# A change to a kernel

A Trainium2 kernel in Tile for eight cores. Each change is traced through the code before it is run; then its result is given, and at the end why.

## The reference

~~~python
import numpy as np
import jax
import jax.numpy as jnp
def _softmax(x, axis=-1):
    return jax.nn.softmax(x, axis=axis)
def _gelu(x):
    return jax.nn.gelu(x, approximate=True)
def _silu(x):
    return jax.nn.silu(x)
def _sigmoid(x):
    return jax.nn.sigmoid(x)
def _layernorm(x, axis=-1, eps=1e-5):
    m = jnp.mean(x, axis=axis, keepdims=True)
    v = jnp.var(x, axis=axis, keepdims=True)
    return (x - m) / jnp.sqrt(v + eps)
def _scatter_add(tgt, idx, src, axis=0):
    return tgt.at[idx].add(src)
def _segment_sum(src, seg, n):
    return jax.ops.segment_sum(src, seg, n)
kernel_name = 'mk_conv_preact_d1_conv_nhwc192_6e5b9d'
def setup_float32(seed: int = 0):
    np.random.seed(seed)
    _w = jnp.asarray
    def _rec_inputs():
        import jax
        import jax.numpy as jnp
        _gk = jax.random.key(0)
        x = -4.65e-05 + 0.9999 * jax.random.normal(jax.random.fold_in(_gk, 1), (4, 256, 256, 192), jnp.float32)
        return x
    x = _rec_inputs()
    def _L0_conv_setup():
        import jax, jax.numpy as jnp
        import numpy as np
        WS = 8
        DR = 2
        HD = 32
        NHEAD = 6
        C = 192
        SHIFT = WS // 2
        DP = WS // DR
        NQ = WS * WS
        NK = DP * DP
        def _rel_index():
            coords = np.array([[i, j] for i in range(WS) for j in range(WS)])
            idx = coords[:, None, :] - coords[None, :, :] + WS - 1
            idx = idx[:, :WS * WS // DR // DR, :]
            return idx
        def _shift_mask(nh, nw):
            p, r, s = (WS, DR, WS - SHIFT)
            m = np.zeros((nh, nw, p, p, p // r, p // r), dtype=bool)
            m[-1, :, :s, :, s // r:, :] = True
            m[-1, :, s:, :, :s // r, :] = True
            m[:, -1, :, :s, :, s // r:] = True
            m[:, -1, :, s:, :, :s // r] = True
            return m.reshape(1, 1, nh * nw, p * p, (p // r) ** 2)
        key = jax.random.key(0)
        ks = jax.random.split(key, 10)
        d = {}
        d['x'] = jax.random.normal(ks[0], (4, 256, 256, C), dtype=jnp.float32)
        sc = C ** (-0.5)
        d['Wq'] = jax.random.normal(ks[1], (C, C), dtype=jnp.float32) * sc
        d['bq'] = jax.random.normal(ks[2], (C,), dtype=jnp.float32) * 0.01
        d['Wk'] = jax.random.normal(ks[3], (C, C), dtype=jnp.float32) * sc
        d['bk'] = jax.random.normal(ks[4], (C,), dtype=jnp.float32) * 0.01
        d['Wv'] = jax.random.normal(ks[5], (C, C), dtype=jnp.float32) * sc
        d['bv'] = jax.random.normal(ks[6], (C,), dtype=jnp.float32) * 0.01
        d['Wo'] = jax.random.normal(ks[7], (C, C), dtype=jnp.float32) * sc
        d['bo'] = jax.random.normal(ks[8], (C,), dtype=jnp.float32) * 0.01
        d['rel_table'] = jax.random.normal(ks[9], (NHEAD, 2 * WS - 1, 2 * WS - 1), dtype=jnp.float32) * 0.02
        return d
    _L0_conv_all = _L0_conv_setup()
    _L0_conv_in = {k: v for k, v in _L0_conv_all.items() if k in ('Wq', 'bq', 'Wk', 'bk', 'Wv', 'bv', 'Wo', 'bo', 'rel_table', )}
    del _L0_conv_all
    return {
        "x": x,
        "L0_conv_Wq": _L0_conv_in["Wq"],
        "L0_conv_bq": _L0_conv_in["bq"],
        "L0_conv_Wk": _L0_conv_in["Wk"],
        "L0_conv_bk": _L0_conv_in["bk"],
        "L0_conv_Wv": _L0_conv_in["Wv"],
        "L0_conv_bv": _L0_conv_in["bv"],
        "L0_conv_Wo": _L0_conv_in["Wo"],
        "L0_conv_bo": _L0_conv_in["bo"],
        "L0_conv_rel_table": _L0_conv_in["rel_table"],
    }
def reference_float32(x, L0_conv_Wq, L0_conv_bq, L0_conv_Wk, L0_conv_bk, L0_conv_Wv, L0_conv_bv, L0_conv_Wo, L0_conv_bo, L0_conv_rel_table):
    import jax
    import jax.numpy as jnp
    def _L0_conv_ref(x, Wq, bq, Wk, bk, Wv, bv, Wo, bo, rel_table):
        import jax, jax.numpy as jnp
        import numpy as np
        WS = 8
        DR = 2
        HD = 32
        NHEAD = 6
        C = 192
        SHIFT = WS // 2
        DP = WS // DR
        NQ = WS * WS
        NK = DP * DP
        def _rel_index():
            coords = np.array([[i, j] for i in range(WS) for j in range(WS)])
            idx = coords[:, None, :] - coords[None, :, :] + WS - 1
            idx = idx[:, :WS * WS // DR // DR, :]
            return idx
        def _shift_mask(nh, nw):
            p, r, s = (WS, DR, WS - SHIFT)
            m = np.zeros((nh, nw, p, p, p // r, p // r), dtype=bool)
            m[-1, :, :s, :, s // r:, :] = True
            m[-1, :, s:, :, :s // r, :] = True
            m[:, -1, :, :s, :, s // r:] = True
            m[:, -1, :, s:, :, :s // r] = True
            return m.reshape(1, 1, nh * nw, p * p, (p // r) ** 2)
        b, H, W, c = x.shape
        nh, nw = (H // WS, W // WS)
        x = jnp.roll(x, (-SHIFT, -SHIFT), axis=(1, 2))
        xw = x.reshape(b, nh, WS, nw, WS, c).transpose(0, 1, 3, 2, 4, 5)
        xd = xw.reshape(b, nh, nw, DP, DR, DP, DR, c).max(axis=(4, 6))
        xq = xw.reshape(b, nh * nw, NQ, c)
        xd = xd.reshape(b, nh * nw, NK, c)
        q = (xq @ Wq + bq).reshape(b, nh * nw, NQ, NHEAD, HD).transpose(3, 0, 1, 2, 4)
        k = (xd @ Wk + bk).reshape(b, nh * nw, NK, NHEAD, HD).transpose(3, 0, 1, 2, 4)
        v = (xd @ Wv + bv).reshape(b, nh * nw, NK, NHEAD, HD).transpose(3, 0, 1, 2, 4)
        scale = HD ** (-0.5)
        attn = jnp.einsum('hbwpc,hbwqc->hbwpq', q * scale, k)
        idx = _rel_index()
        bias = rel_table[:, idx[:, :, 0], idx[:, :, 1]]
        attn = attn + bias[:, None, None]
        mask = jnp.asarray(_shift_mask(nh, nw))
        attn = jnp.where(mask, -jnp.inf, attn)
        probs = jax.nn.softmax(attn, axis=-1)
        out = jnp.einsum('hbwpq,hbwqc->hbwpc', probs, v)
        out = out.transpose(1, 2, 3, 0, 4).reshape(b, nh * nw, NQ, NHEAD * HD)
        out = out @ Wo + bo
        out = out.reshape(b, nh, nw, WS, WS, c).transpose(0, 1, 3, 2, 4, 5).reshape(b, H, W, c)
        out = jnp.roll(out, (SHIFT, SHIFT), axis=(1, 2))
        return out
    def _gn(v, G=32, eps=1e-5):
        B_, H_, W_, C_ = v.shape
        g = v.reshape(B_, H_, W_, G, C_ // G)
        m = jnp.mean(g, axis=(1, 2, 4), keepdims=True)
        s = jnp.var(g, axis=(1, 2, 4), keepdims=True)
        return ((g - m) / jnp.sqrt(s + eps)).reshape(v.shape)
    def _ln_c(v, eps=1e-6):
        m = jnp.mean(v, axis=-1, keepdims=True)
        s = jnp.var(v, axis=-1, keepdims=True)
        return (v - m) / jnp.sqrt(s + eps)
    def _ln_t(v, eps=1e-5):
        m = jnp.mean(v, axis=-1, keepdims=True)
        s = jnp.var(v, axis=-1, keepdims=True)
        return (v - m) / jnp.sqrt(s + eps)
    def _to_tokens(v):
        B_, H_, W_, C_ = v.shape
        return v.reshape(B_, H_ * W_, C_)
    def _from_tokens(t, like):
        return t.reshape(like.shape)
    x = x + _L0_conv_ref(_gn(x), L0_conv_Wq, L0_conv_bq, L0_conv_Wk, L0_conv_bk, L0_conv_Wv, L0_conv_bv, L0_conv_Wo, L0_conv_bo, L0_conv_rel_table)
    return x
_drawn_inputs = setup_float32
def setup_float32(seed=0):
    import zlib
    import numpy as np
    out = dict(_drawn_inputs(seed))
    spreads = {}
    factors = {'L0_conv_bq': 54.664,
     'L0_conv_bk': 64.0,
     'L0_conv_bv': 7.232,
     'L0_conv_bo': 7.412,
     'L0_conv_rel_table': 8.0}
    for name, (base, spread) in spreads.items():
        noise = np.random.default_rng([zlib.crc32(name.encode()), seed]).standard_normal(out[name].shape)
        drawn = base * np.exp(spread * noise) if base else spread * noise
        out[name] = jnp.asarray(drawn.astype(out[name].dtype))
    for name, factor in factors.items():
        out[name] = (out[name] * factor).astype(out[name].dtype)
    return out
def setup_inputs():
    return {k: jnp.asarray(v).astype(jnp.bfloat16) for k, v in setup_float32(0).items()}
def reference(**inputs):
    out = reference_float32(**{k: v.astype(jnp.float32) for k, v in inputs.items()})
    return jax.tree.map(lambda v: v.astype(jnp.bfloat16), out)
~~~

## The kernel

This version passes the check below.

~~~python
import ml_dtypes
import numpy as np
from concourse import bass, mybir
from concourse.kernels.custom_comms.operand import get_peer_info
from concourse.libnrt import PhysicalAddress, logical_to_physical_core_id
BF = mybir.dt.bfloat16
F32 = mybir.dt.float32
ET = mybir.EngineType
ACTF = mybir.ActivationFunctionType
ALU = mybir.AluOpType
AX = mybir.AxisListType
NB = 4
LA = 13
XB = 17
GORD = (0, 1, 2, 3, 7, 4, 5, 6)
NG = 32
SCALE = 32.0 ** -0.5
def input_shard_spec():
    return {}
def rank_pa(arm, r):
    return PhysicalAddress.from_phys(logical_to_physical_core_id(arm.logical - arm.logical % 8 + r))
def row_parts(gr):
    if gr < 7:
        return [(32 * gr + 4, 0, 32)]
    return [(228, 0, 28), (0, 28, 4)]
def host_consts():
    bf = ml_dtypes.bfloat16
    c = {}
    p = np.arange(128)
    g = np.arange(32)
    vm = np.zeros((128, 96), np.float32)
    for h in range(3):
        vm[(p % 64) // 16 == h, h * 32:(h + 1) * 32] = 1
    km = np.concatenate([p[:, None] // 32 == np.arange(4)[None], p[:, None] % 64 // 32 == np.arange(2)[None]], 1).astype(np.float32)
    ga = np.zeros((128, 256), np.float32)
    ga[:32, 0:128] = p[None] // 6 == g[:, None]
    ga[:32, 128:256] = (128 + p[None] % 64) // 6 == g[:, None]
    c["f"] = np.concatenate([vm, km, p[:, None] % 32 == 0, ga], 1).astype(np.float32)
    col = np.arange(64)
    sel = np.zeros((128, 8, 64), np.float32)
    for w in range(8):
        sel[((col % 16) // 4) * 32 + w * 4 + col % 4, w, col] = 1
    t = np.arange(64)
    j, i = t // 8, t % 8
    kn = np.arange(16)
    j2, i2 = kn // 4, kn % 4
    mrow = ((i[:, None] < 4) != (i2[None] < 2)) * -1e30
    mcol = ((j[:, None] < 4) != (j2[None] < 2)) * -1e30
    mr = np.tile(mrow, (2, 6))
    mc = np.tile(mcol, (2, 6))
    mr[:64] = 0
    c["b"] = np.concatenate([np.eye(128), np.ones((128, 32)), mr, sel.reshape(128, 512)], 1).astype(bf)
    tab = np.zeros((8, 128, 96), np.float32)
    tab[7] = mc
    c["mcol"] = tab.astype(bf)
    return c
def kernel(tc, ins, outs):
    nc = tc.nc
    out = outs[0]
    x = ins["x"]
    W = {n: ins["L0_conv_W" + n] for n in "qkvo"}
    B = {n: ins["L0_conv_b" + n] for n in "qkvo"}
    rel = ins["L0_conv_rel_table"]
    hc = {k: nc.inline_tensor(v, name="c_" + k) for k, v in host_consts().items()}
    pid = nc.partition_id()
    is0 = pid == 0
    with (
        tc.sbuf_pool(name="const", bufs=1) as cp,
        tc.sbuf_pool(name="x", bufs=XB) as xp,
        tc.sbuf_pool(name="work", bufs=2) as wp,
        tc.psum_pool(name="gram", bufs=1) as gp,
        tc.psum_pool(name="ps", bufs=7) as sp,
    ):
        cb = cp.tile([128, 768], BF, name="cb")
        cf = cp.tile([128, 359], F32, name="cf")
        mcol = cp.tile([128, 96], BF, name="mcol")
        ident, ones, mrow, selw = cb[:, 0:128], cb[:, 128:160], cb[:, 160:256], cb[:, 256:768]
        vmask, kmask, sel4 = cf[:, 0:96], cf[:, 96:102], cf[:, 102:103]
        gTA, gTB = cf[0:32, 103:231], cf[0:32, 231:359]
        qTA = cp.tile([128, 16, 64], BF, name="qTA")
        qTB = cp.tile([128, 8, 64], BF, name="qTB")
        Kbd = cp.tile([128, 6, 256], BF, name="Kbd")
        Vbd = [cp.tile([128, 16, 96], BF, name=f"Vbd{i}") for i in range(2)]
        P = [cp.tile([128, 8, 2, 64], BF, name="P")] * 2
        aT = [cp.tile([97, 2, 1024], BF, name="aT")] * 2
        osb = [cp.tile([128, 1536], BF, name=f"osb{i}") for i in range(2)]
        land = [cp.tile([128, 7, 1536], BF, name=f"land{i}") for i in range(NB)]
        smine = [cp.tile([32, 2], F32, name=f"smine{i}") for i in range(4)]
        sall = [cp.tile([32, 8, 2], F32, name=f"sall{i}") for i in range(4)]
        xdB = [cp.tile([128, 2, 2, 64], BF, name=f"xdB{i}") for i in range(2)]
        half = cp.tile([32, 1], F32, name="half")
        xg = {}
        def load(G, eng, eng2=None, eng3=None):
            eng2, eng3 = eng2 or eng, eng3 or eng
            b, g = divmod(G, 8)
            t = xp.tile([128, 8, 192], BF, name="xg", tag="xg")
            xg[G] = t
            tf = t[:].rearrange("p j c -> p (j c)")
            c0 = pid * 32
            c1 = ((pid + 1) % 8) * 32
            parts = row_parts(GORD[g])
            if len(parts) == 1:
                r0 = parts[0][0]
                xr = x[b].rearrange("h w c -> (h w) c")[bass.ds(c0 + (r0 * 256 + 4), 32 * 256)].rearrange("(h w j) c -> h w j c", h=32, j=8)
                eng.dma_start(out=tf[:, 0:768], in_=xr[:, 0:4, 0:4, :].rearrange("h w j c -> w h (j c)"))
                eng2.dma_start(out=tf[0:96, 768:1536], in_=xr[:, 0:3, 4:8, :].rearrange("h w j c -> w h (j c)"))
                eng3.dma_start(out=tf[96:128, 768:1536], in_=x[b, r0:r0 + 32, bass.ds(c1, 4), :].rearrange("h j c -> h (j c)"))
                return
            for r0, lo, n in parts:
                xr = x[b, r0:r0 + n]
                for w in range(3):
                    (eng, eng2)[w % 2].dma_start(out=tf[w * 32 + lo:w * 32 + lo + n], in_=xr[:, bass.ds(c0 + 4 + 8 * w, 8), :].rearrange("h j c -> h (j c)"))
                eng3.dma_start(out=tf[96 + lo:96 + lo + n, 0:768], in_=xr[:, bass.ds(c0 + 28, 4), :].rearrange("h j c -> h (j c)"))
                eng3.dma_start(out=tf[96 + lo:96 + lo + n, 768:1536], in_=xr[:, bass.ds(c1, 4), :].rearrange("h j c -> h (j c)"))
        wA = cp.tile([128, 640], BF, name="wA")
        wB = cp.tile([128, 640], BF, name="wB")
        woA = cp.tile([97, 192], BF, name="woA")
        woB = cp.tile([96, 192], BF, name="woB")
        braw = cp.tile([128, 6], BF, name="braw")
        brev = cp.tile([64, 6, 16], BF, name="brev")
        with tc.manual_schedule():
            nc.scalar.dma_start(out=cb[:], in_=hc["b"][:, :])
            for G in range(8):
                load(G, nc.sync, nc.sync, nc.gpsimd)
            nc.gpsimd.memset(half[:], -0.5)
            nc.gpsimd.memset(P[0][:, :, :, 48:64], 0.0)
            nc.gpsimd.memset(aT[0][96:97, 0], 1.0)
            for i in range(2):
                nc.gpsimd.memset(xdB[i][:], 0.0)
            nc.gpsimd.dma_start(out=cf[:], in_=hc["f"][:, :])
            for o, n in ((0, "q"), (192, "k"), (448, "v")):
                nc.gpsimd.dma_start(out=wA[:, o:o + 192], in_=W[n][0:128, :])
                for u in range(2):
                    nc.gpsimd.dma_start(out=wB[u * 64:u * 64 + 64, o:o + 192], in_=W[n][128:192, :])
            nc.vector.memset(braw[:], 0.0)
            for k, n in enumerate("qk"):
                nc.gpsimd.dma_start(out=braw[:, 2 * k:2 * k + 1], in_=B[n][0:128].rearrange("(p o) -> p o", o=1), allow_slow_non_contiguous=True)
                for u in range(2):
                    nc.gpsimd.dma_start(out=braw[u * 64:u * 64 + 64, 2 * k + 1:2 * k + 2], in_=B[n][128:192].rearrange("(p o) -> p o", o=1),
                                        allow_slow_non_contiguous=True)
            nc.gpsimd.dma_start(out=braw[0:96, 4:6], in_=B["v"].rearrange("(c p) -> p c", p=96), allow_slow_non_contiguous=True)
            for h in range(6):
                for kk in range(2):
                    nc.sync.dma_start(
                        out=brev[:, h, kk * 8:(kk + 1) * 8],
                        in_=bass.AP(rel[:].tensor, rel[:].offset + h * 225 + (kk + 6) * 15, [[1, 8], [15, 8], [1, 8]]),
                        allow_slow_non_contiguous=True)
            load(8, nc.sync)
            load(9, nc.sync)
            for G in range(10, XB):
                load(G, nc.sync)
            nc.gpsimd.dma_start(out=mcol[:], in_=hc["mcol"][bass.ds(pid, 1)].rearrange("o p f -> (o p) f"))
            nc.gpsimd.dma_start(out=woA[96:97, :], in_=B["o"].rearrange("(o d) -> o d", o=1))
            nc.gpsimd.dma_start(out=woA[0:96, :], in_=W["o"][0:96, :])
            nc.gpsimd.dma_start(out=woB[:], in_=W["o"][96:192, :])
        ball = cp.tile([128, 6], F32, name="ball")
        bias2 = cp.tile([128, 2, 2, 4, 96], BF, name="bias2")
        def late_consts():
            for w in (wA, wB):
                nc.vector.tensor_copy(out=w[:, 384:448], in_=w[:, 320:384])
            nc.vector.tensor_scalar(out=ball[:, 0:2], in0=braw[:, 0:2], scalar1=SCALE, scalar2=None, op0=ALU.mult)
            nc.vector.tensor_copy(out=ball[:, 2:6], in_=braw[:, 2:6])
        def bias_tiles():
            bias = wp.tile([64, 6, 16], BF, name="bias", tag="bias", bufs=1)
            for kn in range(16):
                j2, i2 = divmod(kn, 4)
                kr = 15 - (i2 * 4 + j2)
                nc.scalar.activation(out=bias[:, :, kn:kn + 1], in_=brev[:, :, kr:kr + 1], func=ACTF.Copy)
            return bias
        def bias_done(bias):
            bps = sp.tile([128, 512], F32, name="bps", tag="ps")
            for w2 in range(2):
                nc.tensor.matmul(out=bps[64 * w2:64 * w2 + 64, 0:96], lhsT=ident[0:64, 0:64],
                                 rhs=bias[:].rearrange("p h k -> p (h k)"), start=True, stop=True)
            nc.scalar.activation(out=bias2[:, 0].rearrange("p s a f -> p (s a) f"), in_=bps[:, 0:96].unsqueeze(1).to_broadcast([128, 8, 96]), func=ACTF.Copy)
            nc.gpsimd.tensor_tensor(out=bias2[:, 0, 1, 2:4, :], in0=bias2[:, 0, 1, 2:4, :], in1=mcol[:].unsqueeze(1).to_broadcast([128, 2, 96]), op=ALU.add)
        def wrap_bias():
            nc.gpsimd.tensor_copy(out=bias2[:, 1], in_=bias2[:, 0])
            rb = bias2[:, 1].rearrange("p s (a o) f -> p (s a) o f", o=2)[:, :, 1, :]
            nc.gpsimd.tensor_tensor(out=rb, in0=rb, in1=mrow.unsqueeze(1).to_broadcast([128, 4, 96]), op=ALU.add)
        gram, Wf, bvec, xT, xd = {}, {}, {}, {}, {}
        def bank(name):
            return sp.tile([128, 512], F32, name=name, tag="ps")
        def bankh(name):
            return sp.tile([128, 1024], BF, name=name, tag="ps")
        sqs, fold = {}, {}
        def squares(G, eng=None):
            sqs[G] = wp.tile([128, 1536], BF, name="sq", tag="sq")
            xf = xg[G][:].rearrange("p j c -> p (j c)")
            if eng == "act":
                nc.scalar.activation(out=sqs[G][:], in_=xf, func=ACTF.Square)
                return
            (eng or nc.gpsimd).tensor_tensor(out=sqs[G][:], in0=xf, in1=xf, op=ALU.mult)
        def sums(G):
            b, g = divmod(G, 8)
            if g == 0:
                gram[b] = gp.tile([128, 512], F32, name="gram", tag="gram")
            gm = gram[b]
            sq = sqs[G]
            xf = xg[G][:].rearrange("p j c -> p (j c)")
            for v, (t, c0) in enumerate(((xf, 0), (sq[:], 192))):
                for j in range(8):
                    q = j % 4
                    nc.tensor.matmul(out=gm[q * 32:q * 32 + 32, c0:c0 + 192], lhsT=ones, rhs=t[:, j * 192:(j + 1) * 192],
                                     start=(g == 0 and v == 0 and j < 4), stop=(g == 7 and v == 1 and j >= 4), skip_group_check=True)
        def stats_red(b):
            gm = gram[b]
            red = fold[b] = wp.tile([128, 2, 32], F32, name="red", tag="red")
            nc.vector.tensor_reduce(out=red[:].rearrange("p s g -> p (s g)"), in_=gm[:, 0:384].rearrange("p (g f) -> p g f", f=6),
                                    axis=AX.X, op=ALU.add)
        def stats_send(cc, b):
            red = fold[b]
            ps = bank("ps")
            for v in range(2):
                nc.tensor.matmul(out=ps[0:32, v:v + 1], lhsT=red[:, v, :], rhs=sel4,
                                 start=(v == 0), stop=(v == 1), skip_group_check=True)
            nc.vector.tensor_copy(out=smine[b][:], in_=ps[0:32, 0:2])
            cc.remote_dma_broadcast_einops(sall[b][:], smine[b][:], remote_sem=cc.sems[2 * NB + 1 + b], repeat="R p f -> S p R f")
            cc.wait_inc(cc.sems[2 * NB + 1 + b], 16, acquire=[sall[b][:]])
        def fold1(b):
            n = 6.0 * 65536.0
            mv = wp.tile([32, 2], F32, name="mv", tag="mv")
            nc.vector.tensor_reduce(out=mv[:], in_=sall[b][:].rearrange("p r f -> p f r"), axis=AX.X, op=ALU.add)
            rm = wp.tile([32, 2], F32, name="rm", tag="rm")
            msq = wp.tile([32, 1], F32, name="msq", tag="msq")
            nc.vector.tensor_scalar(out=rm[:, 1:2], in0=mv[:, 0:1], scalar1=-1.0 / n, scalar2=None, op0=ALU.mult)
            nc.vector.tensor_tensor(out=msq[:], in0=rm[:, 1:2], in1=rm[:, 1:2], op=ALU.mult)
            nc.vector.scalar_tensor_tensor(out=msq[:], in0=mv[:, 1:2], scalar=1.0 / n, in1=msq[:], op0=ALU.mult, op1=ALU.subtract)
            nc.vector.tensor_scalar(out=msq[:], in0=msq[:], scalar1=0.0, scalar2=1e-5, op0=ALU.max, op1=ALU.add)
            nc.gpsimd.tensor_tensor(out=rm[:, 0:1], in0=msq[:], in1=half[:], op=ALU.pow)
            fold[b] = rm
        def fold2(b):
            rm = fold[b]
            ps = bank("ps2")
            nc.tensor.matmul(out=ps[:, 0:2], lhsT=gTA, rhs=rm[:], start=True, stop=False, skip_group_check=True)
            nc.tensor.matmul(out=ps[:, 2:4], lhsT=gTB, rhs=rm[:], start=False, stop=True, skip_group_check=True)
            ch = wp.tile([128, 2, 2], F32, name="ch", tag="ch")
            nc.vector.tensor_copy(out=ch[:].rearrange("p k s -> p (k s)"), in_=ps[:, 0:4])
            wf = wp.tile([128, 2, 640], BF, name="wf", tag="wf")
            for k, w in enumerate((wA, wB)):
                nc.vector.tensor_scalar(out=wf[:, k, 0:192], in0=w[:, 0:192], scalar1=ch[:, k, 0:1], scalar2=SCALE, op0=ALU.mult, op1=ALU.mult)
                nc.vector.tensor_scalar(out=wf[:, k, 192:640], in0=w[:, 192:640], scalar1=ch[:, k, 0:1],
                                        scalar2=None, op0=ALU.mult)
            hl = wp.tile([128, 2, 2], BF, name="hl", tag="hl")
            nc.vector.tensor_copy(out=hl[:, :, 0], in_=ch[:, :, 1])
            nc.vector.tensor_tensor(out=hl[:, :, 1], in0=ch[:, :, 1], in1=hl[:, :, 0], op=ALU.subtract)
            nc.vector.tensor_scalar(out=hl[:, 1, :], in0=hl[:, 1, :], scalar1=0.5, scalar2=None, op0=ALU.mult)
            fold[b] = wf, hl
        def fold3(b):
            wf, hl = fold[b]
            pb = bank("pb")
            jobs = [(0, 128, 0, 0)] + [(128, 192, 64 * u, 2) for u in range(2)] + [(192, 320, 0, 4)]
            jobs += [(320, 448, 0, 6), (448, 544, 0, 8), (544, 640, 0, 10)]
            for n, (c0, c1, lo, o) in enumerate(jobs):
                for k in range(2):
                    nc.tensor.matmul(out=pb[lo:lo + c1 - c0, o:o + 2], lhsT=wf[:, k, c0:c1], rhs=hl[:, k, :],
                                     start=(n == 0 and k == 0), stop=(n == len(jobs) - 1 and k == 1), skip_group_check=True)
            bb = wp.tile([128, 6], F32, name="bb", tag="bb")
            bv = wp.tile([128, 6], F32, name="bv", tag="bv")
            nc.vector.tensor_reduce(out=bb[:, 0:4], in_=pb[:, 0:8].rearrange("p (m u) -> p m u", u=2), axis=AX.X, op=ALU.add)
            nc.vector.tensor_reduce(out=bb[0:96, 4:6], in_=pb[0:96, 8:12].rearrange("p (m u) -> p m u", u=2), axis=AX.X, op=ALU.add)
            nc.vector.tensor_tensor(out=bv[:, 0:4], in0=bb[:, 0:4], in1=ball[:, 0:4], op=ALU.add)
            nc.vector.tensor_tensor(out=bv[0:96, 4:6], in0=bb[0:96, 4:6], in1=ball[0:96, 4:6], op=ALU.add)
            Wf[b], bvec[b] = wf, bv
        def nrow(G):
            return 8
        xTB = {}
        def pool2(dst, src, nj, ni, wst):
            if ni == 8:
                v = src.rearrange("p j (g f u) -> p j g f u", g=2, u=2)
                nc.vector.tensor_tensor(out=dst.rearrange("p g (j f) -> p j g f", j=nj), in0=v[:, :, :, :, 0], in1=v[:, :, :, :, 1], op=ALU.max)
            else:
                v = src.rearrange("p j (h g w i u) -> p j h g w i u", h=2, g=2, w=8, u=2)
                d = dst.rearrange("p g (j w h i) -> p g j w h i", j=nj, w=8, h=2)
                for h in range(2):
                    for g in range(2):
                        nc.vector.tensor_tensor(out=d[:, g, :, :, h, :], in0=v[:, :, h, g, :, :, 0], in1=v[:, :, h, g, :, :, 1], op=ALU.max)
        def t_A(G):
            xT[G] = wp.tile([128, 1024], BF, name="xT", tag="xT")
            xd[G] = wp.tile([128, 2, 128], BF, name="xd", tag="xd")
            tp = bankh("tp")
            for j in range(8):
                nc.tensor.transpose(out=tp[:, j * 128:(j + 1) * 128], in_=xg[G][:, j, 0:128], identity=ident)
            nc.scalar.activation(out=xT[G][:], in_=tp[:], func=ACTF.Copy)
        def pool_A(G):
            m1 = wp.tile([128, 4, 128], BF, name="m1", tag="m1", bufs=1)
            v = xT[G][:].rearrange("p (j u f) -> p j u f", u=2, f=128)
            nc.vector.tensor_tensor(out=m1[:], in0=v[:, :, 0, :], in1=v[:, :, 1, :], op=ALU.max)
            pool2(xd[G][:], m1[:], 4, nrow(G), None)
        def t_B(G):
            xTB[G] = wp.tile([128, 512], BF, name="xTB", tag="xTB")
            tp = bankh("tpb")
            for j in range(4):
                for q in range(2):
                    nc.tensor.transpose(out=tp[64 * q:64 * q + 64, j * 128:(j + 1) * 128], in_=xg[G][:, q * 4 + j, 128:192], identity=ident)
            nc.scalar.activation(out=xTB[G][:], in_=tp[:, 0:512], func=ACTF.Copy)
        def pool_B(G):
            m1 = wp.tile([128, 2, 128], BF, name="m1b", tag="m1b")
            v = xTB[G][:].rearrange("p (j u f) -> p j u f", u=2, f=128)
            nc.vector.tensor_tensor(out=m1[:], in0=v[:, :, 0, :], in1=v[:, :, 1, :], op=ALU.max)
            for q in range(2):
                pool2(xdB[G % 2][64 * q:64 * q + 64, :, q, :], m1[64 * q:64 * q + 64], 2, nrow(G), None)
        qb = {}
        def q_main(G):
            wf, bv = Wf[G // 8], bvec[G // 8]
            qb = [bank("qp") for _ in range(2)]
            for h in range(2):
                nc.tensor.matmul(out=qb[h][:], lhsT=wf[:, 0, 0:128], rhs=xT[G][:, h * 512:(h + 1) * 512], start=True, stop=False, skip_group_check=True)
            for h in range(2):
                nc.tensor.matmul(out=qb[h][:], lhsT=wf[64 * h:64 * h + 64, 1, 0:128], rhs=xTB[G][64 * h:64 * h + 64, :],
                                 start=False, stop=True, skip_group_check=True)
            for h in range(2):
                nc.scalar.activation(out=qTA[:].rearrange("p w (a i) -> p a w i", i=8)[:, h * 4:(h + 1) * 4],
                                     in_=qb[h][:].rearrange("p (a w i) -> p a w i", w=16, i=8), func=ACTF.Identity, bias=bv[:, 0:1])
        def q_rest(G):
            wf, bv = Wf[G // 8], bvec[G // 8]
            qb = [bank("qr") for _ in range(2)]
            xa = xT[G][:].rearrange("p (j w u i) -> p u j w i", w=8, u=2, i=8)
            xb = xTB[G][:].rearrange("p (j w u i) -> p u j w i", w=8, u=2, i=8)
            for q in range(2):
                for h in range(2):
                    nc.tensor.matmul(out=qb[q][64 * h:64 * h + 64, 0:256], lhsT=wf[:, 0, 128:192], rhs=xa[:, h, 4 * q:4 * q + 4],
                                     start=True, stop=False, skip_group_check=True)
            for h in range(2):
                for q in range(2):
                    nc.tensor.matmul(out=qb[q][64 * h:64 * h + 64, 0:256], lhsT=wf[64 * q:64 * q + 64, 1, 128:192],
                                     rhs=xb[64 * q:64 * q + 64, h], start=False, stop=True, skip_group_check=True)
            for q in range(2):
                nc.scalar.activation(out=qTB[:].rearrange("p w (a i) -> p a w i", i=8)[:, 4 * q:4 * q + 4],
                                     in_=qb[q][:, 0:256].rearrange("p (a w i) -> p a w i", w=8, i=8), func=ACTF.Identity, bias=bv[:, 1:2])
        def keys(G):
            b, u = G // 8, G % 2
            wf, bv = Wf[b], bvec[b]
            kp = bank("kp")
            src = (xd[G][:].rearrange("p g k -> p (g k)"), xdB[u][:].rearrange("p g q k -> p (g q k)"))
            for c in range(2):
                for k in range(2):
                    nc.tensor.matmul(out=kp[:, c * 256:(c + 1) * 256], lhsT=wf[:, k, 192 + c * 128:320 + c * 128], rhs=src[k],
                                     start=(c == 0 and k == 0), stop=(c == 1 and k == 1), skip_group_check=True)
            kT = wp.tile([128, 2, 256], BF, name="kT", tag="kT", bufs=1)
            for c in range(2):
                nc.scalar.activation(out=kT[:, c, :], in_=kp[:, c * 256:(c + 1) * 256], func=ACTF.Identity, bias=bv[:, 2 + c:3 + c])
            kTs[G] = kT
        kTs = {}
        def kmasked(G):
            kT = kTs[G]
            for c, h0, h1 in ((0, 0, 4), (1, 4, 6)):
                nc.gpsimd.tensor_tensor(out=Kbd[:, h0:h1], in0=kT[:, c].unsqueeze(1).to_broadcast([128, h1 - h0, 256]),
                                        in1=kmask[:, h0:h1].unsqueeze(2).to_broadcast([128, h1 - h0, 256]), op=ALU.mult)
        vt = {}
        def vtok(G):
            b, u = G // 8, G % 2
            wf = Wf[b]
            vp = bank("vt")
            for g in range(2):
                for k in range(2):
                    nc.tensor.matmul(out=vp[:, g * 192:(g + 1) * 192],
                                     lhsT=xd[G][:, g, :] if k == 0 else xdB[u][:, g].rearrange("p q k -> p (q k)"),
                                     rhs=wf[:, k, 448:640], start=(g == 0 and k == 0), stop=(g == 1 and k == 1), skip_group_check=True)
            vt[G] = wp.tile([128, 2, 192], BF, name="vt", tag="vt", bufs=1)
            nc.scalar.activation(out=vt[G][:].rearrange("p g d -> p (g d)"), in_=vp[:, 0:384], func=ACTF.Copy)
        def vals(G, w4):
            u = G % 2
            vp = bank("vp")
            for w in range(4):
                g, w8 = divmod(w4 * 4 + w, 8)
                for c in range(2):
                    nc.tensor.matmul(out=vp[64 * c:64 * c + 64, w * 96:(w + 1) * 96], lhsT=selw[:, w8 * 64:(w8 + 1) * 64],
                                     rhs=vt[G][:, g, c * 96:(c + 1) * 96], start=(w == 0), stop=(w == 3), skip_group_check=True)
            vps[w4] = vp
        vps = {}
        def vmasked(G, w4):
            u = G % 2
            vp = vps[w4]
            nc.vector.tensor_tensor(out=Vbd[u][:, w4 * 4:w4 * 4 + 4, :], in0=vp[:, 0:384].rearrange("p (w d) -> p w d", d=96),
                                    in1=vmask.unsqueeze(1).to_broadcast([128, 4, 96]), op=ALU.mult)
        Ss = {}
        def kw(lo, hi, h0, h1, w):
            g, w8 = divmod(w, 8)
            return Kbd[lo:hi, h0:h1].rearrange("p h (g j w i) -> p h g j w i", g=2, j=4, w=8)[:, :, g, :, w8, :]
        def scores(G, s):
            g = G % 8
            u = G % 2
            S = Ss[G, s] = bank("S")
            for w2 in range(2):
                lo, hi = 64 * w2, 64 * w2 + 64
                nc.tensor.matmul(out=S[lo:hi, 0:384], lhsT=ident[:, lo:hi], rhs=bias2[:, int(GORD[g] == 7), s],
                                 start=True, stop=False, skip_group_check=True)
            for a in range(4):
                for w2 in range(2):
                    w = (s * 4 + a) * 2 + w2
                    nc.tensor.matmul(out=S[64 * w2:64 * w2 + 64, a * 96:a * 96 + 64], lhsT=qTA[:, w, :], rhs=kw(0, 128, 0, 4, w),
                                     start=False, stop=False, skip_group_check=True)
            for a in range(4):
                for w2 in range(2):
                    lo, hi = 64 * w2, 64 * w2 + 64
                    nc.tensor.matmul(out=S[lo:hi, a * 96 + 64:a * 96 + 96], lhsT=qTB[lo:hi, s * 4 + a, :],
                                     rhs=kw(lo, hi, 4, 6, (s * 4 + a) * 2 + w2), start=False, stop=(a == 3), skip_group_check=True)
        def smax(G, s):
            S = Ss[G, s]
            nm = wp.tile([128, 24], BF, name="nm", tag="nm")
            nc.vector.tensor_reduce(out=nm[:], in_=S[:, 0:384].rearrange("p (h k) -> p h k", k=16), axis=AX.X, op=ALU.max, negate=True)
            Ss[G, s, 1] = nm
        def expo(G, s):
            u = G % 2
            S, nm = Ss[G, s], Ss[G, s, 1]
            nc.tensor.matmul(out=S[:, 0:384], lhsT=ident, rhs=nm[:].unsqueeze(2).to_broadcast([128, 24, 16]),
                             start=False, stop=True, skip_group_check=True)
            nc.scalar.activation(out=P[u][:, s * 4:(s + 1) * 4, :, 0:48], in_=S[:, 0:384].rearrange("p (a c f) -> p a c f", a=4, c=2), func=ACTF.Exp)
        def norm(G, s):
            u = G % 2
            Ph = P[u][:, s * 4:(s + 1) * 4, :, 0:48].rearrange("p a c (h k) -> p (a c) h k", k=16)
            sm = wp.tile([128, 8, 3], F32, name="smt", tag="smt")
            nc.vector.tensor_reduce(out=sm[:], in_=Ph, axis=AX.X, op=ALU.add)
            rs = wp.tile([128, 8, 3], F32, name="rs", tag="rs")
            nc.vector.reciprocal(out=rs[:], in_=sm[:])
            Ss[G, s, 2] = rs
        def normalize(G, s):
            u = G % 2
            rs = Ss[G, s, 2]
            Ph = P[u][:, s * 4:(s + 1) * 4, :, 0:48].rearrange("p a c (h k) -> p (a c) h k", k=16)
            nc.gpsimd.tensor_tensor(out=Ph, in0=Ph, in1=rs[:].unsqueeze(3).to_broadcast([128, 8, 3, 16]), op=ALU.mult)
        PT = {}
        def ptrans(G):
            u = G % 2
            tp = bankh("ptp")
            for a in range(8):
                nc.tensor.transpose(out=tp[:, a * 128:(a + 1) * 128], in_=P[u][:, a].rearrange("p c f -> p (c f)"), identity=ident)
            PT[G] = tp
        def ptcopy(G):
            tp = PT[G]
            PT[G] = wp.tile([128, 8, 128], BF, name="PT", tag="PT", bufs=1)
            nc.vector.tensor_copy(out=PT[G][:].rearrange("p a f -> p (a f)"), in_=tp[:])
        def pv(G, s):
            b, u, ni = G // 8, G % 2, nrow(G)
            bv = bvec[b]
            ap = [bank("ap") for _ in range(2)]
            for wl in range(8):
                w = s * 8 + wl
                a, w2 = divmod(w, 2)
                for c in range(2):
                    nc.tensor.matmul(out=ap[c][0:96, wl * 64:(wl + 1) * 64], lhsT=Vbd[u][64 * c:64 * c + 64, w, :],
                                     rhs=PT[G][64 * c:64 * c + 64, a, 64 * w2:64 * w2 + 64], start=True, stop=True)
            for c in range(2):
                nc.scalar.activation(out=aT[u][0:96, c].rearrange("p (a w i) -> p a w i", w=16, i=ni)[:, :, s * 8:(s + 1) * 8, :],
                                     in_=ap[c][0:96, :].rearrange("p (w a i) -> p a w i", w=8, i=ni), func=ACTF.Identity, bias=bv[0:96, 4 + c:5 + c])
        def proj(G, jj):
            u = G % 2
            fp = bank("fp")
            for q in range(2):
                j = jj * 2 + q
                nc.tensor.matmul(out=fp[:, q * 192:(q + 1) * 192], lhsT=aT[u][0:97, 0, j * 128:(j + 1) * 128], rhs=woA[:],
                                 start=(q == 0), stop=False, skip_group_check=True)
                nc.tensor.matmul(out=fp[:, q * 192:(q + 1) * 192], lhsT=aT[u][0:96, 1, j * 128:(j + 1) * 128], rhs=woB,
                                 start=False, stop=(q == 1), skip_group_check=True)
            fps[jj] = fp
        fps = {}
        def resid(G, jj):
            u = G % 2
            fp = fps[jj]
            nc.vector.tensor_tensor(out=osb[u][:, jj * 384:(jj + 1) * 384], in0=fp[:, 0:384],
                                    in1=xg[G][:, jj * 2:jj * 2 + 2, :].rearrange("p j c -> p (j c)"), op=ALU.add)
        def send(cc, G):
            L = land[G % NB]
            recv, cdone = cc.sems[G % NB], cc.sems[2 * NB]
            for arm in tc.SwitchCoreId([ET.Pool], n=128):
                r = arm.logical % 8
                if r == 0:
                    cc.wait_entry_barrier(synchronizes=[])
                    if NB <= G + 1 < NG:
                        N = G + 1
                        if N > NB:
                            cc.wait_inc(cdone, 7, block_collective=True)
                        for rr in range(1, 8):
                            info = get_peer_info(arm.pa, rank_pa(arm, rr))
                            m = 1 << (info.peer_dma_mask.bit_length() - 1)
                            cc.remote_sem_update(cc.sems[NB + N % NB], pid=info.peer_pid, routing_id=info.peer_routing_id,
                                                 dma_engine_mask=m, release=[land[N % NB][:]], local_sem=cdone)
                    tot = sum(get_peer_info(rank_pa(arm, rr), arm.pa).peer_dma_mask.bit_count() for rr in range(1, 8))
                    cc.wait_inc(recv, tot, acquire=[L[:]])
                    if G == NG - 1:
                        cc.wait_inc(cdone, 7, block_collective=True)
                else:
                    info = get_peer_info(arm.pa, rank_pa(arm, 0))
                    if G >= NB:
                        cc.wait_inc(cc.sems[NB + G % NB], 1, block_collective=True)
                    cc.remote_dma(L[:, r - 1], osb[G % 2][:], remote_sem=recv, pid=info.peer_pid,
                                  routing_id=info.peer_routing_id, dma_engine_mask=info.peer_dma_mask)
        def stores(G):
            b, g = divmod(G, 8)
            L, S = land[G % NB], osb[G % 2]
            ro, wo, hr = 256 * 192, 1536, 32 * 192
            parts = row_parts(GORD[g])
            def st(row, col, dims, src):
                o = out[b, row]
                nc.sync.dma_start(out=bass.AP(o.tensor, o.offset + col * 192, dims), in_=src, cond=is0, cond_hint=False)
            for row, lo, n in parts:
                if len(parts) == 1:
                    st(row, 4, [[wo, 4], [ro, 32], [1, wo]], S[:])
                    for r in range(1, 7):
                        st(row, 32 * r + 4, [[wo, 4], [ro, 32], [1, wo]], L[:, r - 1])
                    st(row, 228, [[wo, 3], [ro, 32], [1, wo]], L[0:96, 6])
                else:
                    for w in range(4):
                        p0 = w * 32 + lo
                        nr = 7 if w < 3 else 6
                        st(row, 4 + 8 * w, [[ro, n], [1, wo]], S[p0:p0 + n])
                        st(row, 36 + 8 * w, [[ro, n], [hr, nr], [1, wo]], L[p0:p0 + n, 0:nr])
                st(row, 252, [[ro, n], [1, 768]], L[96 + lo:96 + lo + n, 6, 0:768])
                st(row, 0, [[ro, n], [1, 768]], L[96 + lo:96 + lo + n, 6, 768:1536])
        with tc.collective(replica_groups=[list(range(8))], shared_outs=[t[:] for t in land] + [t[:] for t in sall],
                           sems=2 * NB + 1 + 4) as cc:
            def on(f, G, *a):
                if 0 <= G < NG:
                    f(G, *a)
            def early(s):
                return [8 + 2 * (s + 2), 9 + 2 * (s + 2)] if s <= 0 else [s + LA]
            def step(s):
                S1, S2, S3 = s + 1, s + 2, s + 3
                fb, fr = divmod(s + LA - 8, 8)
                if not (0 < fb < 4):
                    fr = -1
                if s >= 1:
                    on(load, s + XB - 1, nc.sync)
                if s == 0:
                    wrap_bias()
                if fr == 0:
                    stats_red(fb)
                if fr == 2:
                    fold1(fb)
                if S3 >= 2:
                    on(t_A, S3)
                on(scores, S1, 0)
                on(smax, S1, 0)
                on(scores, S1, 1)
                on(smax, S1, 1)
                if fr == 0:
                    stats_send(cc, fb)
                on(ptrans, s)
                on(ptcopy, s)
                on(keys, S2)
                on(kmasked, S2)
                if fr == 2:
                    fold2(fb)
                if S3 >= 2:
                    on(pool_A, S3)
                on(q_main, S2)
                on(expo, S1, 0)
                on(expo, S1, 1)
                on(norm, S1, 0)
                on(normalize, S1, 0)
                on(pv, s, 0)
                on(vals, S1, 0)
                on(vmasked, S1, 0)
                on(vals, S1, 1)
                on(vmasked, S1, 1)
                for G in early(s):
                    on(sums, G)
                on(norm, S1, 1)
                on(normalize, S1, 1)
                for G in early(s + 1):
                    if s >= 0:
                        on(squares, G)
                on(pv, s, 1)
                on(vals, S1, 2)
                on(vmasked, S1, 2)
                on(vals, S1, 3)
                on(vmasked, S1, 3)
                if S3 >= 2:
                    on(t_B, S3)
                if fr == 2:
                    fold3(fb)
                on(q_rest, S2)
                on(vtok, S2)
                if S3 >= 2:
                    on(pool_B, S3)
                if s < 0:
                    for G in early(s + 1):
                        squares(G, nc.vector if G % 2 else None)
                for jj in range(4):
                    on(proj, s, jj)
                    on(resid, s, jj)
            with tc.manual_schedule():
                for G in range(8):
                    squares(G, nc.vector)
                    sums(G)
                    if G == 3:
                        t_B(0)
                    if G == 5:
                        t_A(0)
                    if G == 6:
                        pool_B(0)
                        pool_A(0)
                stats_red(0)
                stats_send(cc, 0)
                t_B(1)
                t_A(1)
                late_consts()
                bias = bias_tiles()
                fold1(0)
                fold2(0)
                pool_B(1)
                fold3(0)
                bias_done(bias)
                pool_A(1)
                squares(8)
                squares(9, nc.vector)
                for s in range(-2, NG):
                    step(s)
                    if s >= 0:
                        send(cc, s)
                        if s >= 1:
                            stores(s - 1)
                stores(NG - 1)
~~~

## The check

Each version is built for the chip and then run in the instruction-level simulator with its race detector on. The run must end, and the outputs must be finite and agree with the reference within bounds. A version can fail by a data race, a semaphore race, a deadlock, NaN or inf, wrong values, a read of memory that it has not written, or a refusal by the build. The simulator fills memory that was never written with NaN and refuses most reads of bytes that still belong to an earlier tile. Tile gives a tile its slot at its first write; tiles of one tag take their slots in the order in which the code first writes them, while other ready work may be reordered; a deadlock over slots is found when the kernel is built.

## Change 1, to the kernel above

~~~diff
--- before.py
+++ after.py
@@ -69,7 +69,8 @@
         tc.sbuf_pool(name="x", bufs=XB) as xp,
         tc.sbuf_pool(name="work", bufs=2) as wp,
         tc.psum_pool(name="gram", bufs=1) as gp,
-        tc.psum_pool(name="ps", bufs=7) as sp,
+        tc.psum_pool(name="ps", bufs=5) as sp,
+        tc.psum_pool(name="full", bufs=2) as fp2,
     ):
         cb = cp.tile([128, 768], BF, name="cb")
         cf = cp.tile([128, 359], F32, name="cf")
@@ -181,6 +182,8 @@
         gram, Wf, bvec, xT, xd = {}, {}, {}, {}, {}
         def bank(name):
             return sp.tile([128, 512], F32, name=name, tag="ps")
+        def bankf(name):
+            return fp2.tile([128, 512], F32, name=name, tag="full")
         def bankh(name):
             return sp.tile([128, 1024], BF, name=name, tag="ps")
         sqs, fold = {}, {}
@@ -361,7 +364,7 @@
             nc.scalar.activation(out=vt[G][:].rearrange("p g d -> p (g d)"), in_=vp[:, 0:384], func=ACTF.Copy)
         def vals(G, w4):
             u = G % 2
-            vp = bank("vp")
+            vp = bankf("vp") if w4 >= 2 else bank("vp")
             for w in range(4):
                 g, w8 = divmod(w4 * 4 + w, 8)
                 for c in range(2):
@@ -378,19 +381,19 @@
         def kw(lo, hi, h0, h1, w):
             g, w8 = divmod(w, 8)
             return Kbd[lo:hi, h0:h1].rearrange("p h (g j w i) -> p h g j w i", g=2, j=4, w=8)[:, :, g, :, w8, :]
-        def scores(G, s):
-            g = G % 8
-            u = G % 2
-            S = Ss[G, s] = bank("S")
-            for w2 in range(2):
-                lo, hi = 64 * w2, 64 * w2 + 64
-                nc.tensor.matmul(out=S[lo:hi, 0:384], lhsT=ident[:, lo:hi], rhs=bias2[:, int(GORD[g] == 7), s],
-                                 start=True, stop=False, skip_group_check=True)
+        def preload(G):
+            for s in range(2):
+                Ss[G, s] = bankf("S")
+                nc.scalar.activation(out=Ss[G, s][:, 0:384], in_=bias2[:, int(GORD[G % 8] == 7), s].rearrange("p a f -> p (a f)"), func=ACTF.Copy)
+        def scores_main(G, s):
+            S = Ss[G, s]
             for a in range(4):
                 for w2 in range(2):
                     w = (s * 4 + a) * 2 + w2
                     nc.tensor.matmul(out=S[64 * w2:64 * w2 + 64, a * 96:a * 96 + 64], lhsT=qTA[:, w, :], rhs=kw(0, 128, 0, 4, w),
                                      start=False, stop=False, skip_group_check=True)
+        def scores_rest(G, s):
+            S = Ss[G, s]
             for a in range(4):
                 for w2 in range(2):
                     lo, hi = 64 * w2, 64 * w2 + 64
@@ -446,7 +449,7 @@
                                      in_=ap[c][0:96, :].rearrange("p (w a i) -> p a w i", w=8, i=ni), func=ACTF.Identity, bias=bv[0:96, 4 + c:5 + c])
         def proj(G, jj):
             u = G % 2
-            fp = bank("fp")
+            fp = bankf("fp") if jj < 2 else bank("fp")
             for q in range(2):
                 j = jj * 2 + q
                 nc.tensor.matmul(out=fp[:, q * 192:(q + 1) * 192], lhsT=aT[u][0:97, 0, j * 128:(j + 1) * 128], rhs=woA[:],
@@ -494,6 +497,10 @@
             def st(row, col, dims, src):
                 o = out[b, row]
                 nc.sync.dma_start(out=bass.AP(o.tensor, o.offset + col * 192, dims), in_=src, cond=is0, cond_hint=False)
+            if len(parts) == 2:
+                for row, lo, n in parts:
+                    for w in range(4):
+                        st(row, 4 + 8 * w, [[ro, n], [1, wo]], S[w * 32 + lo:w * 32 + lo + n])
             for row, lo, n in parts:
                 if len(parts) == 1:
                     st(row, 4, [[wo, 4], [ro, 32], [1, wo]], S[:])
@@ -504,7 +511,6 @@
                     for w in range(4):
                         p0 = w * 32 + lo
                         nr = 7 if w < 3 else 6
-                        st(row, 4 + 8 * w, [[ro, n], [1, wo]], S[p0:p0 + n])
                         st(row, 36 + 8 * w, [[ro, n], [hr, nr], [1, wo]], L[p0:p0 + n, 0:nr])
                 st(row, 252, [[ro, n], [1, 768]], L[96 + lo:96 + lo + n, 6, 0:768])
                 st(row, 0, [[ro, n], [1, 768]], L[96 + lo:96 + lo + n, 6, 768:1536])
@@ -528,11 +534,14 @@
                     stats_red(fb)
                 if fr == 2:
                     fold1(fb)
+                on(preload, S1)
                 if S3 >= 2:
                     on(t_A, S3)
-                on(scores, S1, 0)
+                on(scores_main, S1, 0)
+                on(scores_main, S1, 1)
+                on(scores_rest, S1, 0)
                 on(smax, S1, 0)
-                on(scores, S1, 1)
+                on(scores_rest, S1, 1)
                 on(smax, S1, 1)
                 if fr == 0:
                     stats_send(cc, fb)
@@ -546,10 +555,10 @@
                     on(pool_A, S3)
                 on(q_main, S2)
                 on(expo, S1, 0)
-                on(expo, S1, 1)
                 on(norm, S1, 0)
                 on(normalize, S1, 0)
                 on(pv, s, 0)
+                on(expo, S1, 1)
                 on(vals, S1, 0)
                 on(vmasked, S1, 0)
                 on(vals, S1, 1)
@@ -581,6 +590,8 @@
                     on(proj, s, jj)
                     on(resid, s, jj)
             with tc.manual_schedule():
+                for _ in range(2):
+                    nc.tensor.matmul(out=bankf("z")[:, 0:384], lhsT=ident, rhs=cb[:, 0:384], start=True, stop=True)
                 for G in range(8):
                     squares(G, nc.vector)
                     sums(G)
~~~

### Trace

1. The hunks in order.
 - Pools: `ps` goes from 7 to 5 buffers; new PSUM pool `full` with 2.
 - `bankf`: a [128, 512] F32 tile, tag `full`.
 - `vals`: w4 = 2, 3 move to `full`.
 - `scores` is split into `preload` (ScalarE copy of `bias2` into two `full` tiles), `scores_main` and `scores_rest`; the two identity matmuls with `start=True` go.
 - `proj`: jj = 0, 1 move to `full`.
 - `stores`: for the wrapped group the own-tile stores of `osb` go first.
 - `step`: `preload(S1)` before `t_A`; both `scores_main` before both `scores_rest`; `expo(S1, 1)` after `pv(s, 0)`.
 - Prologue: two `z` matmuls into `full`.

2. PSUM space. `gram` is one bank (512 fp32 = 2 KiB), `ps` five, `full` two: 8 banks of 8. A `bankh` tile of 1024 bf16 is also 2 KiB. It fits exactly.

3. Are five `ps` buffers enough? Live tiles at each allocation in `step`: `t_A` holds one until its copy; `stats_send`, `ptrans`, `keys` and `fold2` one each; `q_main` two, freed by its two activations; `pv` two; `vals` 0 and 1 one each, with `vmasked` directly behind; `t_B`, `fold3`, `vtok` one; `q_rest` two; `proj` 2 and 3 one each. The score tiles, which used to stay open across some of these, have left the tag. The peak is two, so no waiter depends on a later instruction of this tag.

4. Order in `full`. Prologue: z, z. step(-2): S1 = -1 and s = -2, so nothing. step(-1): `preload(0)` opens two, `vals(0, 2)`, `vals(0, 3)`; `proj(-1)` is skipped. step(0): `preload(1)` two, `vals(1, 2)`, `vals(1, 3)`, `proj(0, 0)`, `proj(0, 1)`. step(31): only the two `proj` tiles.
 The two S tiles end at `expo(S1, 0)` and `expo(S1, 1)`. Does any `full` request lie between `preload` and `expo(S1, 1)`? Only `vals(S1, 0)` and `vals(S1, 1)` come before w4 = 2, and they follow `expo(S1, 1)` and use `ps`. So `vals(S1, 2)` waits for already issued activations. `proj(s, 0)` waits for `vmasked(S1, 2)`, earlier on VectorE. The next `preload` waits for `resid(s, 0)` and `resid(s, 1)`, issued a step before. ScalarE waits on VectorE, which waits on TensorE `proj`, which waits on the earlier `pv` activations. No cycle.

5. Accumulation onto ScalarE data is the central question. `preload` writes S[:, 0:384], and the first matmul there is now `start=False`. The Trainium skill's PSUM page says ScalarE writes do not touch the written-bits, and a matmul without `first_mm` adds only where the bit is set. So the previous matmul user of the bank must leave bits set on columns 0..383 in all four quadrants, or the bias is overwritten.

6. Bits left by `vals(G, 2)` and `vals(G, 3)`: `start=(w == 0)` for c = 0 clears quadrants 0 and 1 and sets columns 0..95; c = 1 does the same in quadrants 2 and 3. Then w = 1, 2, 3 write columns 96..191, 192..287, 288..383 with `start=False`, overwriting clear bits and setting them. All 384 columns are set on 128 partitions.
 Bits left by `proj`: q = 0 has `start=True` on columns 0..191 with M = 128, then the `woB` matmul adds; q = 1 writes 192..383 without start and sets them. Again 0..383, all quadrants.
 A score tile itself clears nothing. So each `full` user keeps the same column range set, whichever of the two slots it receives.

7. First use: step(-1), `preload(0)`. Nothing but the `z` matmuls has written there. `nc.tensor.matmul(out=bankf("z")[:, 0:384], lhsT=ident, rhs=cb[:, 0:384], start=True, stop=True)` sets bits 0..383 with M = 128. `cb` is wholly loaded by the first ScalarE-queue DMA, and 384 ≤ 512 columns. Could the second `z` reuse the first's slot, leaving the other bank with unknown bits? Each call makes a new tile, the tag has two slots and the second is unused at that moment, so taking it needs no wait. Which free slot the allocator prefers after an immediate release is not printed; this stays a small residual risk.

8. Do the later matmuls cover and add properly? Main writes a*96..a*96+63, rest writes a*96+64..a*96+95, for a = 0..3: all 384 columns, both halves w2. Then `expo` adds `nm` over 0:384. Every element gets bias + qk + nm, as before. The old identity matmul with `ident[:, lo:hi]` put bias row lo+p on partition lo+p, the same placement as a straight copy. Input is bf16 and output fp32, so the copy loses nothing, -1e30 included.

9. Legality of `preload`: ScalarE reads SBUF bf16 and writes PSUM in a 4-byte dtype, which the skill allows. `bias2[:, i, s]` is [128, 4, 96], contiguous, flattened to 384. `bias2[:, 0]` is written by `bias_done` before the steps; `bias2[:, 1]` by `wrap_bias` at step 0, first read by `preload(4)` in step 3 (GORD[4] = 7). Written under that name before each read.

10. Bank collisions: `smax(S1, 0)` on VectorE reads one S bank while `scores_rest(S1, 1)` writes the other. Within one tile, the ScalarE write, the matmuls, the VectorE read and the `expo` matmul overlap as accesses of one tile, so Tile orders them. `scores_rest` sends row tile 0 to partitions 0..63 and row tile 64 to 64..127, different quadrants.

11. Split order against single buffers. `qTA`, `qTB`, `Kbd` for S1 were written in the previous step; `kmasked(S2)`, `q_main(S2)`, `q_rest(S2)` still come after all four score calls. Closed.

12. `expo(S1, 1)` after `pv(s, 0)`: it writes `P[:, 4:8]`, whose old contents `ptrans(s)` read earlier in the step; `norm(S1, 1)` still follows it. `nm` has two buffers, and both are consumed before the next step's `smax`. `norm(S1, 0)` reads only P[:, 0:4], from `expo(S1, 0)`.

13. `stores`: for GORD = 7, parts (228, 0, 28) and (0, 28, 4) with w = 0..3 give the same sixteen-byte-for-byte destinations and sources as the deleted line, just earlier. (The count is eight stores, not sixteen.) Destinations remain disjoint from the `L` stores, at columns 4..35 against 36 on. `cond=is0` is unchanged, and no semaphore is added or lost. `scores` has no remaining caller.

14. Weighing. No certain fault on any schedule. The riskiest new access is `scores_main` with `start=False` on ScalarE-written PSUM; it closes through `z`, then `vals` with `start=(w == 0)` and `proj`, each setting columns 0..383. The residue is the slot choice of the second `z`. The forecast is that the version passes.

Verdict before the run: it passes the check (chance of passing: 85 in 100).

### Result

The version passed the check.

## Why change 1 passed

A near version gave wrong values:

~~~text
AssertionError: relative error 2.813801e-02 > 2e-2
assert 0.028138008885007924 < 0.02
~~~

From that version to this one:

~~~diff
--- before.py
+++ after.py
@@ -70,5 +70,6 @@
         tc.sbuf_pool(name="work", bufs=2) as wp,
         tc.psum_pool(name="gram", bufs=1) as gp,
-        tc.psum_pool(name="ps", bufs=7) as sp,
+        tc.psum_pool(name="ps", bufs=5) as sp,
+        tc.psum_pool(name="full", bufs=2) as fp2,
     ):
         cb = cp.tile([128, 768], BF, name="cb")
@@ -182,4 +183,6 @@
         def bank(name):
             return sp.tile([128, 512], F32, name=name, tag="ps")
+        def bankf(name):
+            return fp2.tile([128, 512], F32, name=name, tag="full")
         def bankh(name):
             return sp.tile([128, 1024], BF, name=name, tag="ps")
@@ -362,5 +365,5 @@
         def vals(G, w4):
             u = G % 2
-            vp = bank("vp")
+            vp = bankf("vp") if w4 >= 2 else bank("vp")
             for w in range(4):
                 g, w8 = divmod(w4 * 4 + w, 8)
@@ -381,5 +384,5 @@
         def preload(G):
             for s in range(2):
-                Ss[G, s] = bank("S")
+                Ss[G, s] = bankf("S")
                 nc.scalar.activation(out=Ss[G, s][:, 0:384], in_=bias2[:, int(GORD[G % 8] == 7), s].rearrange("p a f -> p (a f)"), func=ACTF.Copy)
         def scores_main(G, s):
@@ -447,5 +450,5 @@
         def proj(G, jj):
             u = G % 2
-            fp = bank("fp")
+            fp = bankf("fp") if jj < 2 else bank("fp")
             for q in range(2):
                 j = jj * 2 + q
@@ -553,8 +556,8 @@
                 on(q_main, S2)
                 on(expo, S1, 0)
-                on(expo, S1, 1)
                 on(norm, S1, 0)
                 on(normalize, S1, 0)
                 on(pv, s, 0)
+                on(expo, S1, 1)
                 on(vals, S1, 0)
                 on(vmasked, S1, 0)
@@ -588,4 +591,6 @@
                     on(resid, s, jj)
             with tc.manual_schedule():
+                for _ in range(2):
+                    nc.tensor.matmul(out=bankf("z")[:, 0:384], lhsT=ident, rhs=cb[:, 0:384], start=True, stop=True)
                 for G in range(8):
                     squares(G, nc.vector)
~~~

The riskiest place is `scores_main`: its first matmul has `start=False` on a bank that only `preload` has just written. The Trainium skill's PSUM page decides it: ScalarE writes leave the written-bits alone, and a matmul without the start flag adds only where the bit is set. The bias therefore survives only if the bank's previous TensorE user left bits set on columns 0 to 383 in all four quadrants. In the code the `full` tag has only such users: the `z` matmuls, `vals` with w4 = 2 and 3 (`start=(w == 0)`, then three more 96-column writes in each half), `proj` with jj = 0 and 1, and score tiles, which clear nothing.

The near version took `bank("S")` from the shared `ps` tag. Other tiles there leave clear bits in that range: `qr` restarts the bank and writes 0:256, `ps2` writes four columns, and the bf16 transposes clear bits and, on the skill's measurements, set none. The next score matmul then overwrites the bias instead of adding to it. That gives finite numbers, matching the error of 2.81e-2 against 2e-2. The message names no bank, so which predecessor did it is only likely. The expo move does not bear on this.

On a chip. No chip run of this version is shown, and a pass in the simulator leaves that open.

The trace in hindsight. The forecast was right. Steps 5 to 8 decided it: they name the bit rule and show that each `full` user covers columns 0 to 383.

Step 13 is false in "columns 4..35 against 36 on": `st(row, 0, [[ro, n], [1, 768]], ...)` also writes `L` data to columns 0 to 3 (768 / 192 = 4). The stores are still disjoint. Its "sixteen" is corrected there to eight (two parts times four).

Step 7 left open which slot the second `z` takes. The pass shows no damage from it in the simulator; the allocator's rule is not printed.

To carry over. When a ScalarE write replaces the start matmul of an accumulation, list every earlier matmul or transpose that can use the same PSUM slot, and check that each leaves written-bits set on all columns and quadrants that the next matmul adds to, the first use included.
